# A change to a kernel

A Trainium2 kernel in raw Bass. Each change is traced through the code before it is run; then its result is given, and at the end why.

## The inputs

The reference program's inputs, by name, type and shape:

~~~text
x: float32 [100000, 96]
src: int32 [50000]
dst: int32 [50000]
edge_attr_32: float32 [50000, 32]
edge_attr_96: float32 [50000, 96]
L0_gnn_mW1: float32 [128, 96]
L0_gnn_mb1: float32 [96]
L0_gnn_mW2: float32 [96, 96]
L0_gnn_mb2: float32 [96]
L0_gnn_gW1: float32 [128, 96]
L0_gnn_gb1: float32 [96]
L0_gnn_gW2: float32 [96, 1]
L0_gnn_gb2: float32 [1]
L0_gnn_uW1: float32 [192, 96]
L0_gnn_ub1: float32 [96]
L0_gnn_uW2: float32 [96, 96]
L0_gnn_ub2: float32 [96]
L0_gnn_ln_g: float32 [96]
L0_gnn_ln_b: float32 [96]
L1_gnn_Wm1: float32 [192, 96]
L1_gnn_bm1: float32 [96]
L1_gnn_Wm2: float32 [96, 96]
L1_gnn_bm2: float32 [96]
L1_gnn_Wu1: float32 [192, 96]
L1_gnn_bu1: float32 [96]
L1_gnn_Wu2: float32 [96, 96]
L1_gnn_bu2: float32 [96]
L2_gnn_W: float32 [96, 96]
L2_gnn_b: float32 [96]
L3_gnn_W0: float32 [96, 96]
L3_gnn_b0: float32 [96]
L3_gnn_W1: float32 [96, 96]
L3_gnn_b1: float32 [96]
L3_gnn_W2: float32 [96, 96]
L3_gnn_b2: float32 [96]
~~~

## The kernel

This version passes the check below. Parts that the changes do not touch are left out, as marked.

~~~python
from contextlib import ExitStack
import concourse.bass as bass
from concourse import mybir
F32 = mybir.dt.float32
F16 = mybir.dt.float16
I32 = mybir.dt.int32
ALU = mybir.AluOpType
ACT = mybir.ActivationFunctionType
P = 128
D = 96
DA = 32
N = 100000
E = 50000
G = 4
GE = G * P
EG = 98
ET = EG * G
E_PAD = EG * GE
# ... lines 19 to 21 left out
HI, LO = 98, 1024
# ... lines 23 to 33 left out
    def __init__(self, sem, base=0):
        self.sem, self.base = sem, base
def need(eng, count, value):
    sem, base = (count.sem, count.base) if isinstance(count, Count) else (count, 0)
    if not isinstance(value, int) or value > 0:
        eng.wait_ge(sem, value + base)
class Group:
# ... lines 41 to 43 left out
    def shift(self, by):
        return Group(self.turn, self.c + by)
    def at(self, slots):
        return self.c % slots
    def use(self, slots):
        return self.c // slots if self.turn is None else self.turn * (UNROLL // slots) + self.c // slots
def landed(g, slots, dmas=1):
    return 16 * dmas * (g.use(slots) + 1)
def freed(g, slots, dmas=1):
    return 16 * dmas * g.use(slots)
def ended(n, slots, s, dmas=1):
# ... lines 55 to 57 left out
def pipelined(eng, n, stages):
    most = max(stage[1] for stage in stages)
    last = max([n + most] + [stage[2] for stage in stages if len(stage) > 2])
    first = (most + 2 * UNROLL - 1) // UNROLL * UNROLL
    turns = (n - 1 - first) // UNROLL
    def step(g):
        for stage, lag, *always in stages:
            if g.turn is not None or (always and g.c < always[0]) or (not always and 0 <= g.c - lag < n):
                stage(g.shift(-lag))
    for i in range(first):
        step(Group(None, i))
    with eng.Fori(0, turns) as turn:
        for c in range(UNROLL):
            step(Group(turn, first + c))
    for i in range(first + turns * UNROLL, last):
        step(Group(None, i))
def build(nc, a, out):
    with ExitStack() as ctx:
        def sb(name, shape, dt=F32):
            return ctx.enter_context(nc.sbuf_tensor(name, shape, dt))
        def sem(name):
            return ctx.enter_context(nc.semaphore(name))
        def dram(name, shape, dt=F32):
# ... lines 81 to 86 stand in the diff
        c1 = dram("c1", (E_PAD + 1, D))
        c2 = dram("c2", (E_PAD + 1, D))
        ident = sb("ident", [P, P])
        before = sb("before", [HI, HI])
# ... lines 91 to 93 left out
        home_i = sb("home_i", [HI, LO], I32)
        mw1 = sb("mw1", [D + DA, D])
# ... lines 96 to 101 stand in the diff
        wm2 = sb("wm2", [D + 1, D])
        wu1 = sb("wu1", [D, 2, D])
# ... lines 104 to 106 left out
        bias = sb("bias", [D, 5])
        rows = sb("rows", [P, 5, D])
# ... lines 109 to 114 stand in the diff
        src_at = sb("src_at", [P, ET])
        dst_at = sb("dst_at", [P, ET])
# ... lines 117 to 136 left out
        idx = sb("idx", [P, 6, 2, G], I32)
        idx_out = sb("idx_out", [P, 3, G], I32)
        got = sb("got", [P, 3, 2, GI, 2])
        xs = sb("xs", [P, 6, G, D])
        xd = sb("xd", [P, 6, G, D])
# ... lines 142 to 147 left out
        var = sb("var", [P, 3 * G])
# ... lines 149 to 152 left out
        res = sb("res", [P, 2, 3 * G])
        root1 = sb("root1", [P, 3 * G])
        rstd = sb("rstd", [P, 3, 3, G])
        nmr = sb("nmr", [P, 3, 3, G])
        scaled = sb("scaled", [P, 3, 2, G])
# ... lines 158 to 160 left out
        m1 = sb("m1", [D + 1, 2, GE])
        g1 = sb("g1", [D + 1, 2, GE])
        u1 = sb("u1", [D + 1, 2, GE])
        v1 = g1
# ... lines 165 to 175 stand in the diff
        yg = sb("yg", [P, 2, G, D])
        yx = sb("yx", [P, G, D])
        xb = sb("xb", [P, 3, G, D])
        dego = xb[0:HI, :, :, :].rearrange("p s c d -> p (s c d)")[:, 0:LO]
        xn = sb("xn", [P, 6, G, D])
        blk = xn[0:LB, 0:4, :, :].rearrange("p s c d -> p (s c d)").rearrange("p (k b e) -> p k b e", k=3, b=4)
        xo = sb("xo", [P, 3, G, D])
        oo = sb("oo", [P, 3, G, D])
        bank = [ctx.enter_context(nc.psum_tensor(f"bank{i}", [P, 512], F32)) for i in range(8)]
        def tok(b, w=D):
            return b[:, 0:G * w].rearrange("p (a c) -> p a c", c=w)
# ... lines 187 to 203 left out
        sp_turn = sem("sp_turn")
        nd_made = sem("nd_made")
# ... lines 206 to 211 stand in the diff
            made = {}
            for name in counts:
                made[name] = Count(sem(f"{tag}_{name}")) if after is None else \
                    Count(after[name].sem, after[name].base + after["n"] * after["counts"][name])
            for name, (many, dmas) in slots.items():
                made[name] = []
                for s in range(many):
                    if after is None:
                        made[name].append(Count(sem(f"{tag}_{name}{s}")))
                        continue
                    extra = 16 if name == "attr" and s == (EG - 1) % many else 0
                    last = after[name][s]
                    base = last.base + ended(after["n"], many, s, after["slots"][name][1]) + extra
                    made[name].append(Count(last.sem, base))
            for name in own:
                made[name] = Count(sem(f"{tag}_{name}"))
            return dict(made, n=n, counts=counts, slots=slots)
# ... lines 229 to 249 stand in the diff
            return g.turn is None and g.c == n - 1
        def node_view(t, first):
# ... lines 252 to 260 left out
        def _(sp):
            def load(dst, src):
                sp.dma_start(dst, src).then_inc(weights_in, 16)
# ... lines 264 to 266 left out
            for st, name in ((st_s, "src"), (st_d, "dst")):
                sp.dma_start(st[0:whole, :], a[name][0:whole * ET].rearrange("(p t) -> p t", t=ET)).then_inc(staged, 16)
                sp.dma_start(st[whole:whole + 1, 0:E - whole * ET],
                             a[name][whole * ET:E].rearrange("(p t) -> p t", p=1)).then_inc(staged, 16)
            sp.wait_ge(staged, 64)
            sp.dma_start(srcp.rearrange("(p t) -> p t", t=ET), st_s[:]).then_inc(scratch_out, 16)
            sp.dma_start(dstp[1:1 + E_PAD].rearrange("(p t) -> p t", t=ET), st_d[:]).then_inc(scratch_out, 16)
# ... lines 274 to 279 stand in the diff
            load(gw1[:], a["L0_gnn_gW1"][:, :])
            for w, name, b in ((mw2, "L0_gnn_mW2", "L0_gnn_mb2"), (gw2, "L0_gnn_gW2", "L0_gnn_gb2"),
# ... lines 282 to 294 left out
            for k, name in enumerate(("L0_gnn_ln_g", "L0_gnn_ln_b", "L3_gnn_b0", "L3_gnn_b1", "L3_gnn_b2")):
                load(rows[:, k, :], a[name].partition_broadcast(P))
# ... lines 297 to 302 stand in the diff
                .then_inc(info_out, 16)
            def dense_load(g):
                need(sp, dn["upd"], 4 * (g.j - 5))
                sp.sem_inc(sp_turn, 1)
                need(sp, dn["xb"], g.j - 5)
                sp.sem_inc(sp_turn, 1)
                sp.dma_start(xd[:, g.at(6), :, :], node_view(a["x"], node_start(g.j))).then_inc(dn["x_in"][g.at(6)].sem, 16)
            def dense_store_x1(g):
                need(sp, dn["upd"], 4 * (g.j + 1))
                if is_last_group(g, NG):
                    before = g.shift(-1)
# ... lines 314 to 317 left out
            def dense_store_x2(g):
# ... lines 319 to 321 left out
                if is_last_group(g, NG):
                    before = g.shift(-1)
# ... lines 324 to 330 left out
            def edge_phase(ph, t, last, behind):
                attr = a["edge_attr_32"] if ph is e0 else a["edge_attr_96"]
                into = hs[:, :, :, D:D + DA] if ph is e0 else drop[:, :, :, :]
                def edge_load(g):
                    s = g.at(3)
                    if ph is e0:
                        need(sp, ph["tr"], g.j - 2)
                        sp.sem_inc(sp_turn, 1)
# ... lines 339 to 349 stand in the diff
                        rest = E - first - full * P
                        sp.dma_start(into[:, s, 0:full, :], attr[first:first + full * P, :]
                                     .rearrange("(c p) d -> p c d", p=P)).then_inc(ph["attr"][s].sem, 16)
# ... lines 353 to 369 stand in the diff
                    source = e1 if k == 0 else conv[0]
                    for s in range(3):
                        need(sp, source["x_out"][s], ended(EG, 3, s))
# ... lines 373 to 389 stand in the diff
                def conv_store(g):
                    need(sp, ph["upd"], 2 * (g.j + 1))
                    sp.sem_inc(sp_turn, 1)
# ... lines 393 to 401 stand in the diff
                need(sp, conv[2]["x_out"][s], ended(EG, 3, s))
                need(sp, conv[3]["scattered"][s], ended(EG, 3, s, G))
# ... lines 404 to 406 left out
        def _(pool):
            nc.gpsimd.memset(ident[:], 0.0).then_inc(consts, 1)
            nc.gpsimd.memset(before[:], 0.0).then_inc(consts, 1)
# ... lines 410 to 440 left out
                    .then_inc(dn["xb"].sem, 1)
# ... lines 442 to 476 left out
                        .then_inc(ph["xb"].sem, 1)
# ... lines 478 to 513 left out
                                            neg_half[:, 0:1].broadcast_to([P, G]), ALU.pow).then_inc(ph["std"].sem, 1)
# ... lines 515 to 517 left out
        def _(act):
            def normed(into, x, b, q):
                for c in range(G):
                    ins = nc.scalar.activation(into[:, c, :], x[:, c, :], ACT.Relu, bias=nmr[:, b, q, c:c + 1],
                                               scale=rstd[:, b, q, c:c + 1])
                return ins
            def hot_rows(g):
                need(act, counted, g.j - 1)
                for which in range(2):
                    ins = nc.scalar.activation(apart[:, g.at(2), which, :], iota_hi[:], ACT.Square,
                                               bias=hi_of[:, which, bass.ds(g.j, 1)], scale=-1.0)
# ... lines 529 to 537 left out
                normed(hd[:, g.at(3), :, :], xd[:, g.at(6), :, :], g.at(3), 0).then_inc(dn["norm"].sem, 1)
# ... lines 539 to 542 left out
            def norm_y(g):
# ... lines 544 to 546 left out
                for c in range(G):
                    ins = nc.scalar.activation(yg[:, g.at(2), c, :], y[:, g.at(2), c, :], ACT.Identity,
                                               bias=nmr[:, b, 1, c:c + 1], scale=rstd[:, b, 1, c:c + 1])
# ... lines 550 to 554 left out
            def gelu1(g):
                need(act, dn["z1"], g.j + 1)
                need(act, dn["u1"], g.j - 1)
                nc.scalar.activation(u1[0:D, g.at(2), :], bank[1][0:D, :], ACT.Gelu, bias=bias[:, 2:3])\
                    .then_inc(dn["g1"].sem, 1)
            def evac2(g):
                need(act, dn["t2"], g.j + 1)
                need(act, dn["z2"], g.j - 1)
                nc.scalar.activation(hsT[0:D, g.at(2), :], bank[3][0:D, :], ACT.Copy).then_inc(dn["r2"].sem, 1)
            def relu2(g):
                need(act, dn["z2"], g.j + 1)
                need(act, dn["u2"], g.j - 1)
                nc.scalar.activation(v1[0:D, g.at(2), :], bank[4][0:D, :], ACT.Relu, bias=bias[:, 4:5])\
                    .then_inc(dn["g2"].sem, 1)
# ... lines 569 to 587 stand in the diff
                    b = g.shift(2).at(3)
                    need(act, ph["root"], ROOT * (g.j + 2 + 1))
# ... lines 590 to 593 left out
                    normed(hd[:, g.at(6), :, :], xd[:, g.at(6), :, :], b, 1).then_inc(ph["norm"].sem, 1)
                def evac(g):
# ... lines 596 to 599 left out
                    nc.scalar.activation(hdT[:, g.at(6), :], bank[1][0:D, :], ACT.Copy).then_inc(ph["trr"].sem, 1)
                def hidden(g):
                    need(act, ph["hid"], g.j + 1)
                    need(act, ph["tok"], g.j - 1)
                    if first:
                        nc.scalar.activation(m1[0:D, g.at(2), :], bank[2][0:D, :], ACT.Gelu, bias=bias[:, 0:1])
                        nc.scalar.activation(g1[0:D, g.at(2), :], bank[3][0:D, :], ACT.Gelu, bias=bias[:, 1:2])\
                            .then_inc(ph["act"].sem, 1)
# ... lines 608 to 634 stand in the diff
                def rows_in(g):
                    b = g.at(3)
                    need(act, ph["seg"], g.j - 1)
                    if k == 0:
                        need(act, ph["nmr"], g.j + 1)
                        normed(msg[:, g.at(2), :, 0:D], xs[:, g.at(6), :, :], b, 0).then_inc(ph["h"].sem, 1)
# ... lines 641 to 645 left out
                    for c in range(G):
                        if k == 1:
                            ins = nc.scalar.activation(msg[:, g.at(2), c, 0:D], xs[:, g.at(6), c, :], ACT.Relu,
                                                       bias=scaled[:, b, 1, c:c + 1], scale=scaled[:, b, 0, c:c + 1])
                        else:
                            ins = nc.scalar.activation(msg[:, g.at(2), c, 0:D], xs[:, g.at(6), c, :], ACT.Relu,
                                                       scale=now[:, g.at(6), 0, c:c + 1])
# ... lines 653 to 659 stand in the diff
            pe.wait_ge(consts, 7)
            for k in range(3):
# ... lines 662 to 681 left out
            def products(into, w, x, done):
                nc.tensor.matmul(into, w, x, start=True, stop=True).then_inc(done.sem, 1)
# ... lines 684 to 688 left out
                ins.then_inc(dn["t1"].sem, 1)
# ... lines 690 to 722 left out
            for ph in (e0, e1):
                first = ph is e0
                def tr(g):
# ... lines 726 to 734 left out
                    ins.then_inc(ph["tr"].sem, 1)
                def hid(g):
                    need(pe, ph["trr"], g.j + 1)
                    need(pe, ph["act"], g.j)
                    if first:
                        nc.tensor.matmul(bank[2][0:D, :], mw1[:], hsT[:, g.at(2), :], start=True, stop=True)
                        products(bank[3][0:D, :], gw1[:], hsT[:, g.at(2), :], ph["hid"])
                    else:
# ... lines 743 to 770 stand in the diff
                        .then_inc(ph["z"].sem, 1)
                def upd_u(g):
                    need(pe, ph["g"], g.j + 1)
                    need(pe, ph["upd"], 5 * (g.j - 1) + 1 if first else g.j)
                    for c in range(G):
                        ins = nc.tensor.matmul(tok(bank[7])[:, c, :], u1[:, g.at(2), c * P:(c + 1) * P],
# ... lines 777 to 804 stand in the diff
            nc.vector.memset(st_s[:], NO_NODE).then_inc(pad_set, 1)
            nc.vector.memset(st_d[:], NO_NODE).then_inc(pad_set, 1)
# ... lines 807 to 816 left out
            nc.vector.memset(aggT[:, 2, :], 0.0).then_inc(const_step, 1)
# ... lines 818 to 824 left out
            for k in range(3):
                dve.wait_ge(blk_t, k + 1)
                nc.vector.tensor_copy(cols[:, k, :], bank[0][:, 0:ET]).then_inc(col_step, 1)
# ... lines 828 to 833 stand in the diff
            nc.vector.tensor_scalar(out_at[:], cols[:, 1, :], -FAR, None, ALU.add)
            nc.vector.tensor_scalar(in_tab[:], cols[:, 1, :], 0.0, None, ALU.is_ge).then_inc(col_step, 1)
# ... lines 836 to 839 left out
            nc.vector.tensor_tensor(is_last[:], is_last[:], in_tab[:], ALU.mult).then_inc(col_step, 1)
# ... lines 841 to 844 left out
            nc.vector.tensor_tensor(out_at[:], out_at[:], is_last[:], ALU.mult).then_inc(col_step, 1)
# ... lines 846 to 874 left out
            def degree_roots(into, of, scratch, done):
                p, q, r, t = scratch
                v = nc.vector
                def then(ins, step):
                    ins.then_inc(done, 1)
                    dve.wait_ge(done, step)
# ... lines 881 to 889 left out
                then(v.scalar_tensor_tensor(out=into, in0=q, scalar=CUBE[2], in1=t, op0=ALU.add, op1=ALU.mult), 10)
            x_flat = [b[:, :, :, :].rearrange("p s c d -> p (s c d)") for b in (xs, xd, hd)]
# ... lines 892 to 897 stand in the diff
                    ins = nc.vector.bn_stats(stats[:, q, c, :], x[:, c, :])
                ins.then_inc(step.sem, 1)
                need(dve, step, at + 1)
                dve.sem_inc(dve_turn, 1)
# ... lines 902 to 905 left out
                dve.sem_inc(dve_turn, 1)
            def roots_of(ph, readers):
                def roots(g):
# ... lines 909 to 951 left out
            def update_y(step, g, hd_slot, u_bank, per, b, q):
                nc.vector.tensor_tensor(y[:, g.at(2), :, :], hd[:, hd_slot, :, :], tok(u_bank), ALU.add)\
                    .then_inc(step.sem, 1)
                need(dve, step, per * g.j + 1)
                moments(y[:, g.at(2), :, :], mv[:, b, q, :, :], q, step, per * g.j + 1)
            def update_x(ph, g, lag, per, q, into, shifted):
                b = g.shift(lag).at(3)
                need(dve, ph["root"], ROOT * (g.j + lag + 1))
                dve.sem_inc(dve_turn, 1)
                for c in range(G):
                    ins = nc.vector.scalar_tensor_tensor(out=yg[:, g.at(2), c, :], in0=y[:, g.at(2), c, :],
                                                         scalar=mv[:, b, q, c, 0:1], in1=rows[:, 0, :],
                                                         op0=ALU.subtract, op1=ALU.mult)
                ins.then_inc(ph["upd"].sem, 1)
                need(dve, ph["upd"], per * g.j + 4)
                for c in range(G):
                    ins = nc.vector.scalar_tensor_tensor(out=into[:, c, :], in0=yg[:, g.at(2), c, :],
                                                         scalar=rstd[:, b, q, c:c + 1], in1=shifted[:, c, :],
                                                         op0=ALU.mult, op1=ALU.add)
                ins.then_inc(ph["upd"].sem, 1)
# ... lines 972 to 985 left out
                    .then_inc(dn["upd"].sem, 1)
                need(dve, dn["upd"], 4 * g.j + 1)
                nc.vector.tensor_tensor(xn[:, g.at(6), :, :], yx[:], xb[:, g.at(3), :, :], ALU.add)\
                    .then_inc(dn["upd"].sem, 1)
# ... lines 990 to 1003 left out
                    .then_inc(dn["idx"].sem, 1)
# ... lines 1005 to 1011 left out
            def read_dense(g):
                done = ((dn["norm"], g.j - 2), (dn["norm_y"], g.j - 4), (dn["norm2"], g.j - 6))
# ... lines 1014 to 1024 left out
            nc.vector.tensor_scalar(in_tab[:], row_src[:], float(E_PAD), float(E_PAD + N), ALU.is_lt, ALU.mult)\
                .then_inc(idx_step, 1)
# ... lines 1027 to 1074 stand in the diff
                def take_idx(g):
                    s = g.at(6)
                    need(dve, ph["xs"][s], freed(g, 6, G))
                    need(dve, ph["xd"][s], freed(g, 6, G))
                    dve.sem_inc(dve_turn, 1)
                    nc.vector.tensor_copy(idx[:, s, 0, :], (src_at if first else row_src)[:, bass.ds(g.j * G, G)])
                    nc.vector.tensor_copy(idx[:, s, 1, :], (dst_at if first else row_dst)[:, bass.ds(g.j * G, G)])\
                        .then_inc(ph["idx"].sem, 1)
                def edge_moments(g):
# ... lines 1084 to 1086 left out
                    dve.sem_inc(dve_turn, 1)
# ... lines 1088 to 1090 left out
                    ins.then_inc(ph["mom"].sem, 1)
                    need(dve, ph["mom"], 2 * g.j + 1)
                    dve.sem_inc(dve_turn, 1)
                    for q in range(2):
                        for c in range(G):
# ... lines 1096 to 1116 stand in the diff
                        .then_inc(ph["upd"].sem, 1)
                def read_rows(g):
                    return ((ph["norm"], g.j - 4 if g.turn is not None else min(g.j - 4, EG)),)
                if not first:
                    for s in range(3):
# ... lines 1122 to 1134 stand in the diff
            for k, ph in enumerate(conv):
                m = D + 1 if k == 0 else D
                where = (row_src, row_src3, row_srcc, row_srcc)[k]
                before_ph = e1 if k == 0 else conv[k - 1]
                for s in range(3):
# ... lines 1140 to 1147 stand in the diff
                    need(dve, ph["h"], g.j - 5)
                    need(dve, ph["upd"], 2 * (g.j - 5))
                    dve.sem_inc(dve_turn, 1)
# ... lines 1151 to 1153 left out
                    nc.vector.tensor_copy(idx[:, s, 0, :], where[:, bass.ds(g.j * G, G)]).then_inc(ph["idx"].sem, 1)
                def row_moments(g):
                    need(dve, ph["xs"][g.at(6)], landed(g, 6, G))
                    dve.sem_inc(dve_turn, 1)
# ... lines 1158 to 1161 left out
                        .then_inc(ph["var"].sem, 1)
# ... lines 1163 to 1169 left out
                        .then_inc(ph["nmr"].sem, 1)
# ... lines 1171 to 1175 left out
                        .then_inc(ph["scaled"].sem, 1)
                def finish(g):
# ... lines 1178 to 1189 left out
                        nc.vector.tensor_copy(deg[:, bass.ds(g.j * G, G)], u[:, :, D]).then_inc(ph["upd"].sem, 1)
# ... lines 1191 to 1195 left out
                        ins.then_inc(ph["upd"].sem, 1)
# ... lines 1197 to 1202 left out
                    if k < 3:
                        ins.then_inc(ph["upd"].sem, 2)
                        return
                    ins.then_inc(ph["upd"].sem, 1)
                    nc.vector.tensor_copy(idx_out[:, o, :], out_at[:, bass.ds(g.j * G, G)])
                    need(dve, ph["upd"], 2 * g.j + 1)
# ... lines 1209 to 1219 stand in the diff
_INS = ['x', 'src', 'dst', 'edge_attr_32', 'edge_attr_96',
        'L0_gnn_mW1', 'L0_gnn_mb1', 'L0_gnn_mW2', 'L0_gnn_mb2', 'L0_gnn_gW1', 'L0_gnn_gb1', 'L0_gnn_gW2',
# ... lines 1222 to 1241 left out
~~~

## The check

Each version is built for the chip and then run in the instruction-level simulator with its race detector on. The run must end, and the outputs must be finite and agree with the reference within bounds. A version can fail by a data race, a semaphore race, a deadlock, NaN or inf, wrong values, a read of memory that it has not written, or a refusal by the build. The simulator fills memory that was never written with NaN and refuses most reads of bytes that still belong to an earlier tile.

## Change 1, to the kernel above

~~~diff
--- before.py
+++ after.py
@@ -81,6 +81,7 @@
             return nc.dram_tensor(name, shape, dt, kind="Internal").ap()
         srcp = dram("srcp", (E_PAD,), I32)
         dstp = dram("dstp", (E_PAD + 2,), I32)
+        goes_d = dram("goes_d", (E_PAD,))
         info_d = dram("info_d", (HI * LO, 2))
         t1 = dram("t1", (E_PAD + N, D))
         t2 = dram("t2", (E_PAD + N + E_PAD, D))
@@ -96,6 +97,7 @@
         gw1 = sb("gw1", [D + DA, D])
         mw2 = sb("mw2", [D + 1, D])
         gw2 = sb("gw2", [D + 1, 1])
+        gw2_wide = sb("gw2_wide", [D + 1, D])
         uw1 = sb("uw1", [D, 2, D])
         uw2 = sb("uw2", [D + 1, D])
         wm1 = sb("wm1", [D, 2, D])
@@ -109,6 +111,8 @@
         relu_b2 = sb("relu_b2", [P, D])
         st_s = sb("st_s", [P, ET], I32)
         st_d = sb("st_d", [P, ET], I32)
+        st_p = sb("st_p", [P, ET], I32)
+        st_goes = sb("st_goes", [P, ET])
         edge_pad = sb("edge_pad", [1, 2], I32)
         blk_i = sb("blk_i", [LB, 3, 4, P], I32)
         cols = sb("cols", [P, 3, ET])
@@ -165,11 +169,10 @@
         gate = sb("gate", [P, 2, 2, G])
         now = sb("now", [P, 6, 2, G])
         msg = sb("msg", [P, 2, G, D + 1])
-        same = sb("same", [P, 3, G, P])
-        iota_lo_i = same[:, 0:2, :, :].rearrange("p s c e -> p (s c e)").bitcast(I32)
-        goes_on = sb("goes_on", [P, 3, G, P])
-        minus_prev = sb("minus_prev", [P, 3, G])
-        dst_row = sb("dst_row", [P, 3, GE + 1], I32)
+        goes = sb("goes", [P, 3, GE])
+        iota_lo_i = goes[:, 0:2, :].rearrange("p s e -> p (s e)").bitcast(I32)
+        tanh_g = sb("tanh_g", [D, 2, GE])
+        msgT = sb("msgT", [D, 2, GE])
         drop = sb("drop", [P, 3, G, D])
         aggT = sb("aggT", [D + 1, 3, GE])
         y = sb("y", [P, 2, G, D])
@@ -206,6 +209,9 @@
         ns_made = sem("ns_made")
         dve_turn = sem("dve_turn")
         rows_ready = sem("rows_ready")
+        prev_in = sem("prev_in")
+        goes_made = sem("goes_made")
+        goes_out = sem("goes_out")
         idx_step = sem("idx_step")
         n_weights = [0]
         def Phase(tag, n, counts, slots, own=(), after=None):
@@ -229,21 +235,19 @@
         dn = Phase("dense", NG, dict(norm=1, mom=2, t1=1, r1=1, z1=1, g1=1, u1=1, upd=4, yu=3, t2=1, r2=1, z2=1, g2=1,
                                      u2=1, fin=1, norm2=1, norm_y=1, xb=1, oo=1, idx=1, kept=1),
                    dict(x_in=(6, 1), x1_out=(6, 1), x2_out=(3, 1), o_out=(3, 1), got=(3, 2 * GI)), ["root"])
-        e0 = Phase("edge", EG, dict(idx=1, mom=2, norm=1, same=2, on=2, tr=1, trr=1, hid=1, act=1, tok=1, msg=3, seg=1,
-                                    agg=G, z=1, g=1, u=1, upd=5, xb=1),
-                   dict(xs=(6, G), xd=(6, G), attr=(3, 1), dst=(3, 1), x_out=(3, 1)), ["root0"])
-        e1 = Phase("edge", EG, dict(e0["counts"], on=0, msg=1, upd=1, xb=0), e0["slots"], ["root1"], after=e0)
-        e0["by_act"], e1["by_act"] = True, False
+        e0 = Phase("edge", EG, dict(idx=1, mom=2, norm=1, tr=1, trr=1, hid=1, act=1, tok=1, gate=1, msg=1, seg=0,
+                                    agg=1, z=1, g=1, u=1, upd=5, xb=1),
+                   dict(xs=(6, G), xd=(6, G), attr=(3, 1), goes=(3, 1), x_out=(3, 1)), ["root0"])
+        e1 = Phase("edge", EG, dict(e0["counts"], gate=0, seg=1, upd=1, xb=0), e0["slots"], ["root1"], after=e0)
         e0["root"], e1["root"] = e0["root0"], e1["root1"]
         conv = []
         for k in range(4):
             conv.append(Phase(
-                "conv", EG, dict(idx=1, mom=2 if k < 2 else 0, var=k < 2, std=k < 2, nmr=k < 2, scaled=1 if k == 1 else 0, same=2, on=2 * (k < 2), h=1, seg=1,
-                                 agg=G, u=1, upd=2),
-                dict(xs=(6, G), dst=(3, 1), res=(6, 1 if k in (0, 3) else 0), x_out=(3, 1 if k < 3 else 0),
+                "conv", EG, dict(idx=1, mom=2 if k < 2 else 0, var=k < 2, std=k < 2, nmr=k < 2, scaled=1 if k == 1 else 0, h=1, seg=1,
+                                 agg=1, u=1, upd=2),
+                dict(xs=(6, G), goes=(3, 1), res=(6, 1 if k in (0, 3) else 0), x_out=(3, 1 if k < 3 else 0),
                      scattered=(3, G if k == 3 else 0)),
                 after=conv[k - 1] if k else None))
-            conv[k]["by_act"] = k < 2
         def node_start(j):
             return min(j * GE, N - GE) if isinstance(j, int) else j * GE
         def is_last_group(g, n):
@@ -274,6 +278,7 @@
             sp.dma_start(dstp[0:1].rearrange("(p t) -> p t", p=1), edge_pad[:, 0:1]).then_inc(scratch_out, 16)
             sp.dma_start(dstp[E_PAD + 1:E_PAD + 2].rearrange("(p t) -> p t", p=1), edge_pad[:, 1:2]).then_inc(scratch_out, 16)
             sp.wait_ge(scratch_out, 64)
+            sp.dma_start(st_p[:], dstp[0:E_PAD].rearrange("(p t) -> p t", t=ET)).then_inc(prev_in, 16)
             for k, flat in enumerate((srcp, dstp[1:1 + E_PAD], dstp[2:2 + E_PAD])):
                 sp.dma_start(blk_i[:, k, :, :], flat.rearrange("(b t p) -> t b p", t=LB, p=P)).then_inc(blocks_in, 16)
             load(mw1[:], a["L0_gnn_mW1"][:, :])
@@ -297,6 +302,8 @@
             sp.wait_ge(weights_in, 16 * n_weights[0])
             for c, k in ((c1, 2), (c2, 3)):
                 sp.dma_start(c[E_PAD:E_PAD + 1, :], rows[0:1, k, :]).then_inc(rows_ready, 16)
+            sp.wait_ge(goes_made, 1)
+            sp.dma_start(goes_d.rearrange("(p t) -> p t", t=ET), st_goes[:]).then_inc(goes_out, 16)
             sp.wait_ge(table_step, 7)
             sp.wait_ge(ns_made, 10)
             sp.dma_start(info_d.rearrange("(h l) c -> h (l c)", l=LO), info[:].rearrange("h l c -> h (l c)"))\
@@ -339,11 +346,8 @@
                     else:
                         need(sp, ph["msg"], g.j - 2)
                         sp.sem_inc(sp_turn, 1)
-                    need(sp, ph["same"], 2 * (g.j - 2))
+                    need(sp, ph["agg"], g.j - 2)
                     sp.sem_inc(sp_turn, 1)
-                    if ph["by_act"]:
-                        need(sp, ph["on"], 2 * (g.j - 2))
-                        sp.sem_inc(sp_turn, 1)
                     first = g.j * GE
                     if is_last_group(g, EG):
                         full = (E - first) // P
@@ -353,17 +357,16 @@
                         sp.dma_start(into[0:rest, s, full, :], attr[E - rest:E, :]).then_inc(ph["attr"][s].sem, 16)
                     else:
                         sp.dma_start(into[:, s, :, :], edge_view(attr, first)).then_inc(ph["attr"][s].sem, 16)
-                    sp.dma_start(dst_row[:, s, :], dstp[bass.ds(first, GE + 1)].partition_broadcast(P))\
-                        .then_inc(ph["dst"][s].sem, 16)
+                    sp.dma_start(goes[0:D, s, :], goes_d[bass.ds(first, GE)].partition_broadcast(D))\
+                        .then_inc(ph["goes"][s].sem, 16)
                 def edge_store(g):
                     need(sp, ph["upd"], last * (g.j + 1))
                     sp.sem_inc(sp_turn, 1)
                     sp.dma_start(edge_view(t, g.j * GE), xo[:, g.at(3), :, :]).then_inc(ph["x_out"][g.at(3)].sem, 16)
                 pipelined(sp, EG, [(edge_load, 1), (edge_store, behind)])
             need(sp, dn["t2"], NG)
-            edge_phase(e0, t1, 5, 9)
-            need(sp, e0["on"], 2 * EG)
-            sp.sem_inc(sp_turn, 1)
+            sp.wait_ge(goes_out, 16)
+            edge_phase(e0, t1, 5, 8)
             edge_phase(e1, t2, 1, 7)
             for k, ph in enumerate(conv):
                 if k in (0, 3):
@@ -373,17 +376,14 @@
                 if k == 0:
                     need(sp, e1["upd"], EG)
                 def conv_load(g):
-                    need(sp, ph["same"], 2 * (g.j - 2))
+                    need(sp, ph["agg"], g.j - 2)
                     sp.sem_inc(sp_turn, 1)
-                    if ph["by_act"]:
-                        need(sp, ph["on"], 2 * (g.j - 2))
-                        sp.sem_inc(sp_turn, 1)
                     if k in (0, 3):
                         sp.sem_inc(sp_turn, 1)
                         need(sp, ph["upd"], 2 * (g.j - 5))
                     sp.sem_inc(sp_turn, 1)
-                    sp.dma_start(dst_row[:, g.at(3), :], dstp[bass.ds(g.j * GE, GE + 1)].partition_broadcast(P))\
-                        .then_inc(ph["dst"][g.at(3)].sem, 16)
+                    sp.dma_start(goes[:, g.at(3), :], goes_d[bass.ds(g.j * GE, GE)].partition_broadcast(P))\
+                        .then_inc(ph["goes"][g.at(3)].sem, 16)
                     if k in (0, 3):
                         first = g.j * GE + (E_PAD + N if k == 3 else 0)
                         sp.dma_start(xd[:, g.at(6), :, :], edge_view(t2, first)).then_inc(ph["res"][g.at(6)].sem, 16)
@@ -393,9 +393,7 @@
                     t, first = ((t2, E_PAD + N), (c1, 0), (c2, 0))[k]
                     sp.dma_start(edge_view(t, g.j * GE + first), xo[:, g.at(3), :, :])\
                         .then_inc(ph["x_out"][g.at(3)].sem, 16)
-                need(sp, e1["same"] if k == 0 else conv[k - 1]["same"], 2 * EG)
-                if k in (1, 2):
-                    need(sp, conv[k - 1]["on"], 2 * EG)
+                need(sp, e1["agg"] if k == 0 else conv[k - 1]["agg"], EG)
                 pipelined(sp, EG, [(conv_load, 1)] + ([(conv_store, 7)] if k < 3 else []))
             for s in range(3):
                 need(sp, conv[1]["x_out"][s], ended(EG, 3, s))
@@ -569,19 +567,6 @@
             act.wait_ge(const_step, 1)
             act.wait_ge(weights_in, 16 * n_weights[0])
             pipelined(act, NG, [(gelu1, 1), (relu2, 5), (norm1, 0), (norm2, 4), (evac1, 0), (norm_y, 2), (evac2, 4)])
-            def goes_on_of(ph):
-                def carries(g):
-                    s = g.at(3)
-                    need(act, ph["same"], 2 * (g.j + 1))
-                    need(act, ph["agg"], G * (g.j - 2))
-                    for c in range(G):
-                        ins = nc.scalar.activation(goes_on[:, s, c, :], dst_row[:, s, 1 + c * P:1 + (c + 1) * P],
-                                                   ACT.Square, bias=minus_prev[:, s, c:c + 1])
-                    ins.then_inc(ph["on"].sem, 1)
-                    need(act, ph["on"], 2 * g.j + 1)
-                    nc.scalar.activation(goes_on[:, s, :, :], goes_on[:, s, :, :], ACT.Relu, bias=1.0, scale=-1.0)\
-                        .then_inc(ph["on"].sem, 1)
-                return carries
             for ph in (e0, e1):
                 first = ph is e0
                 def norms(g):
@@ -608,27 +593,18 @@
                     else:
                         nc.scalar.activation(m1[0:D, g.at(2), :], bank[2][0:D, :], ACT.Relu, bias=bias[:, 3:4])\
                             .then_inc(ph["act"].sem, 1)
-                def message(g):
-                    mg = tok(bank[4], D + 1)
+                def half_gate(g):
                     need(act, ph["tok"], g.j + 1)
-                    nc.scalar.activation(gate[:, g.at(2), 0, :], mg[:, :, D], ACT.Tanh, scale=0.5)\
-                        .then_inc(ph["msg"].sem, 1)
-                    need(act, ph["msg"], 3 * g.j + 1)
-                    nc.scalar.activation(gate[:, g.at(2), 1, :], gate[:, g.at(2), 0, :], ACT.Copy, scale=0.5, bias=0.5)\
-                        .then_inc(ph["msg"].sem, 1)
-                    need(act, ph["seg"], g.j - 1)
-                    need(act, ph["msg"], 3 * g.j + 2)
-                    for c in range(G):
-                        ins = nc.scalar.activation(msg[:, g.at(2), c, 0:D], mg[:, c, 0:D], ACT.Copy,
-                                                   scale=gate[:, g.at(2), 1, c:c + 1])
-                    ins.then_inc(ph["msg"].sem, 1)
+                    need(act, ph["msg"], g.j - 1)
+                    nc.scalar.activation(tanh_g[:, g.at(2), :], bank[5][0:D, :], ACT.Tanh, scale=0.5)\
+                        .then_inc(ph["gate"].sem, 1)
                 def update_act(g):
                     need(act, ph["z"], g.j + 1)
                     need(act, ph["u"], g.j - 1)
                     nc.scalar.activation(u1[0:D, g.at(2), :], bank[6][0:D, :], ACT.Gelu if first else ACT.Relu,
                                          bias=bias[:, 2:3] if first else bias[:, 4:5]).then_inc(ph["g"].sem, 1)
                 if first:
-                    pipelined(act, EG, [(norms, 2), (message, 4), (update_act, 6), (hidden, 3), (evac, 2), (goes_on_of(ph), 3)])
+                    pipelined(act, EG, [(half_gate, 4), (update_act, 5), (norms, 2), (hidden, 3), (evac, 2)])
                 else:
                     pipelined(act, EG, [(norms, 2), (evac, 2), (update_act, 5), (hidden, 2)])
             for k, ph in enumerate(conv):
@@ -653,7 +629,7 @@
                     ins.then_inc(ph["h"].sem, 1)
                 if k >= 2:
                     need(act, ph["idx"], 1)
-                pipelined(act, EG, [(rows_in, 3), (goes_on_of(ph), 2)] if k < 2 else [(rows_in, 3)])
+                pipelined(act, EG, [(rows_in, 3)])
         @block.tensor
         def _(pe):
             pe.wait_ge(weights_in, 16 * n_weights[0])
@@ -743,28 +719,26 @@
                         nc.tensor.matmul(bank[2][0:D, :], wm1[:, 0, :], hsT[0:D, g.at(2), :], start=True, stop=False)
                         nc.tensor.matmul(bank[2][0:D, :], wm1[:, 1, :], hdT[:, g.at(6), :], start=False, stop=True)\
                             .then_inc(ph["hid"].sem, 1)
-                def tokens(g):
+                def messages(g):
                     need(pe, ph["act"], g.j + 1)
-                    need(pe, ph["msg"], 3 * g.j if first else g.j)
-                    mg = tok(bank[4], D + 1)
-                    for c in range(G):
-                        ins = nc.tensor.matmul(mg[:, c, 0:D], m1[:, g.at(2), c * P:(c + 1) * P],
-                                               (mw2 if first else wm2)[:], start=True, stop=True)
-                        if first:
-                            ins = nc.tensor.matmul(mg[:, c, D:D + 1], g1[:, g.at(2), c * P:(c + 1) * P], gw2[:],
-                                                   start=True, stop=True)
+                    need(pe, ph["msg"], g.j)
+                    if first:
+                        nc.tensor.matmul(bank[5][0:D, :], gw2_wide[:], g1[:, g.at(2), :], start=True, stop=True)
+                        products(bank[4][0:D, :], mw2[:], m1[:, g.at(2), :], ph["tok"])
+                        return
+                    for c in range(G):
+                        ins = nc.tensor.matmul(tok(bank[4])[:, c, :], m1[:, g.at(2), c * P:(c + 1) * P], wm2[:],
+                                               start=True, stop=True)
                     ins.then_inc(ph["tok"].sem, 1)
-                def seg(g):
-                    need(pe, ph["msg"], 3 * (g.j + 1) if first else g.j + 1)
-                    need(pe, ph["same"], 2 * (g.j + 1))
-                    need(pe, ph["agg"], G * g.j)
-                    for c in range(G):
-                        ins = nc.tensor.matmul(bank[5][0:D, c * P:(c + 1) * P], msg[:, g.at(2), c, 0:D],
-                                               same[:, g.at(3), c, :], start=True, stop=True)
+                def turn_messages(g):
+                    need(pe, ph["msg"], g.j + 1)
+                    need(pe, ph["agg"], g.j)
+                    for c in range(G):
+                        ins = nc.tensor.transpose(bank[5][0:D, c * P:(c + 1) * P], msg[:, g.at(2), c, 0:D], ident[:])
                     ins.then_inc(ph["seg"].sem, 1)
                 def upd_z(g):
                     w = uw1 if first else wu1
-                    need(pe, ph["agg"], G * (g.j + 1))
+                    need(pe, ph["agg"], g.j + 1)
                     need(pe, ph["g"], g.j)
                     nc.tensor.matmul(bank[6][0:D, :], w[:, 0, :], hdT[:, g.at(6), :], start=True, stop=False)
                     nc.tensor.matmul(bank[6][0:D, :], w[:, 1, :], aggT[0:D, g.at(3), :], start=False, stop=True)\
@@ -777,28 +751,26 @@
                                                (uw2 if first else wu2)[:], start=True, stop=True)
                     ins.then_inc(ph["u"].sem, 1)
                 if first:
-                    pipelined(pe, EG, [(seg, 5), (tokens, 4), (upd_u, 7), (upd_z, 6), (hid, 3), (tr, 2)])
+                    pipelined(pe, EG, [(messages, 4), (upd_u, 6), (upd_z, 5), (hid, 3), (tr, 2)])
                 else:
-                    pipelined(pe, EG, [(seg, 4), (tokens, 3), (tr, 2), (upd_z, 5), (hid, 2), (upd_u, 5)])
+                    pipelined(pe, EG, [(turn_messages, 4), (messages, 3), (tr, 2), (upd_z, 5), (hid, 2), (upd_u, 5)])
                 need(pe, ph["upd"], (5 if first else 1) * EG)
             for k, ph in enumerate(conv):
                 m = D + 1 if k == 0 else D
-                def seg(g):
+                def turn_rows(g):
                     need(pe, ph["h"], g.j + 1)
-                    need(pe, ph["same"], 2 * (g.j + 1))
-                    need(pe, ph["agg"], G * (g.j - 1))
-                    for c in range(G):
-                        ins = nc.tensor.matmul(bank[g.at(2)][0:m, c * P:(c + 1) * P], msg[:, g.at(2), c, 0:m],
-                                               same[:, g.at(3), c, :], start=True, stop=True)
+                    need(pe, ph["agg"], g.j - 1)
+                    for c in range(G):
+                        ins = nc.tensor.transpose(bank[g.at(2)][0:m, c * P:(c + 1) * P], msg[:, g.at(2), c, 0:m], ident[:])
                     ins.then_inc(ph["seg"].sem, 1)
                 def apply_w(g):
-                    need(pe, ph["agg"], G * (g.j + 1))
+                    need(pe, ph["agg"], g.j + 1)
                     need(pe, ph["upd"], 2 * (g.j - 1))
                     for c in range(G):
                         ins = nc.tensor.matmul(tok(bank[2 + g.at(2)], m)[:, c, :], aggT[0:m, g.at(3), c * P:(c + 1) * P],
                                                w2[:] if k == 0 else w3[:, k - 1, :], start=True, stop=True)
                     ins.then_inc(ph["u"].sem, 1)
-                pipelined(pe, EG, [(seg, 4), (apply_w, 5)])
+                pipelined(pe, EG, [(turn_rows, 4), (apply_w, 5)])
                 need(pe, ph["upd"], 2 * EG)
         @block.vector
         def _(dve):
@@ -828,6 +800,9 @@
             dve.wait_ge(col_step, 3)
             nc.vector.tensor_scalar(src_at[:], cols[:, 0, :], 0.0, None, ALU.max)
             nc.vector.tensor_scalar(dst_at[:], cols[:, 1, :], 0.0, None, ALU.max)
+            dve.wait_ge(prev_in, 16)
+            nc.vector.tensor_tensor(st_goes[:], st_d[:], st_p[:], ALU.is_equal).then_inc(goes_made, 1)
+            dve.wait_ge(goes_made, 1)
             nc.vector.tensor_copy(st_s[:], cols[:, 0, :])
             nc.vector.tensor_copy(st_d[:], cols[:, 1, :])
             nc.vector.tensor_tensor(is_last[:], cols[:, 1, :], cols[:, 2, :], ALU.not_equal)
@@ -892,6 +867,8 @@
             degree_roots(info[:, :, 1], dego,
                          [b[0:HI, i * LO:(i + 1) * LO] for b in x_flat[0:2] for i in range(2)], ns_made)
             dve.wait_ge(weights_in, 16 * n_weights[0])
+            nc.vector.tensor_scalar(uw1[:, 1, :], uw1[:, 1, :], 0.5, None, ALU.mult)
+            nc.vector.tensor_copy(gw2_wide[:], gw2[:, 0:1].broadcast_to([D + 1, D]))
             nc.vector.tensor_scalar(relu_b2[:], rows[:, 4, :], 0.0, None, ALU.max).then_inc(idx_step, 1)
             def moments(x, into, q, step, at):
                 for c in range(G):
@@ -1027,48 +1004,17 @@
             dve.wait_ge(idx_step, 2)
             nc.vector.tensor_tensor(row_src3[:], row_src[:], in_tab[:], ALU.add).then_inc(idx_step, 1)
             dve.wait_ge(idx_step, 3)
-            def match_of(ph):
-                def match(g):
-                    s = g.at(3)
-                    need(dve, ph["dst"][s], landed(g, 3))
-                    need(dve, ph["seg"], g.j - 2)
-                    need(dve, ph["agg"], G * (g.j - 2))
+            def sums_of(ph, source, made, m, done):
+                def sums(g):
+                    s, before = g.at(3), (g.at(3) + 2) % 3
+                    need(dve, made, g.j + 1)
+                    need(dve, ph["goes"][s], landed(g, 3))
+                    need(dve, done, g.j - 2)
                     dve.sem_inc(dve_turn, 1)
-                    here = dst_row[:, s, 1:1 + GE].rearrange("p (c e) -> p c e", e=P)
-                    nc.vector.tensor_tensor(
-                        same[:, s, :, :], here,
-                        cols[:, 1, bass.ds(g.j * G, G)].unsqueeze(2).broadcast_to([P, G, P]),
-                        ALU.is_equal).then_inc(ph["same"].sem, 1)
-                    if not ph["by_act"]:
-                        nc.vector.tensor_tensor(
-                            goes_on[:, s, :, :], here,
-                            dst_row[:, s, 0:GE].rearrange("p (c e) -> p c e", e=P)[:, :, 0:1].broadcast_to([P, G, P]),
-                            ALU.is_equal).then_inc(ph["same"].sem, 1)
-                        return
-                    need(dve, ph["on"], 2 * (g.j - 2))
-                    dve.sem_inc(dve_turn, 1)
-                    nc.vector.tensor_scalar(
-                        minus_prev[:, s, :], dst_row[:, s, 0:GE].rearrange("p (c e) -> p c e", e=P)[:, :, 0],
-                        -1.0, None, ALU.mult).then_inc(ph["same"].sem, 1)
-                return match
-            def sums_of(ph, b, m, done):
-                def sums(g):
-                    s = g.at(3)
-                    need(dve, ph["seg"], g.j + 1)
-                    if ph["by_act"]:
-                        need(dve, ph["on"], 2 * (g.j + 1))
-                    else:
-                        need(dve, ph["same"], 2 * (g.j + 1))
-                    need(dve, done, g.j - 2)
-                    need(dve, ph["agg"], G * g.j)
-                    dve.sem_inc(dve_turn, 1)
-                    for c in range(G):
-                        carried = aggT[0:m, s, c * P - 1:c * P] if c else aggT[0:m, (s + 2) % 3, GE - 1:GE]
-                        if c:
-                            need(dve, ph["agg"], G * g.j + c)
-                        nc.vector.scalar_tensor_tensor(
-                            out=aggT[0:m, s, c * P:(c + 1) * P], in0=goes_on[0:m, s, c, :], scalar=carried,
-                            in1=b(g)[0:m, c * P:(c + 1) * P], op0=ALU.mult, op1=ALU.add).then_inc(ph["agg"].sem, 1)
+                    need(dve, ph["agg"], g.j)
+                    nc.vector.tensor_tensor_scan(aggT[0:m, s, :], goes[0:m, s, :], source(g),
+                                                 aggT[0:m, before, GE - 1:GE], ALU.mult, ALU.add)\
+                        .then_inc(ph["agg"].sem, 1)
                 return sums
             for ph in (e0, e1):
                 first = ph is e0
@@ -1096,21 +1042,27 @@
                             ins = nc.vector.bn_aggr(mv[:, b, q, c, :], stats[:, q, c, :])
                     ins.then_inc(ph["mom"].sem, 1)
                     need(dve, ph["mom"], 2 * g.j + 2)
+                def times_gate(g):
+                    need(dve, ph["gate"], g.j + 1)
+                    need(dve, ph["agg"], g.j - 1)
+                    nc.vector.scalar_tensor_tensor(out=msgT[:, g.at(2), :], in0=tanh_g[:, g.at(2), :], scalar=1.0,
+                                                   in1=bank[4][0:D, :], op0=ALU.add, op1=ALU.mult)\
+                        .then_inc(ph["msg"].sem, 1)
                 def times_drop(g):
                     need(dve, ph["tok"], g.j + 1)
                     need(dve, ph["attr"][g.at(3)], attr_landed(g))
                     need(dve, ph["seg"], g.j - 1)
-                    nc.vector.tensor_tensor(msg[:, g.at(2), :, 0:D], tok(bank[4], D + 1)[:, :, 0:D],
+                    nc.vector.tensor_tensor(msg[:, g.at(2), :, 0:D], tok(bank[4]),
                                             drop[:, g.at(3), :, :], ALU.mult).then_inc(ph["msg"].sem, 1)
                 def new_y(g):
                     need(dve, ph["u"], g.j + 1)
                     dve.sem_inc(dve_turn, 1)
-                    update_y(ph["upd"], g, g.at(6), bank[7], 5, g.shift(8).at(3), 2)
+                    update_y(ph["upd"], g, g.at(6), bank[7], 5, g.shift(7).at(3), 2)
                 def new_x(g):
                     need(dve, ph["x_out"][g.at(3)], freed(g, 3))
                     if first:
                         need(dve, ph["xb"], g.j + 1)
-                        update_x(ph, g, 8, 5, 2, xo[:, g.at(3), :, :], xn[:, g.at(6), :, :])
+                        update_x(ph, g, 7, 5, 2, xo[:, g.at(3), :, :], xn[:, g.at(6), :, :])
                         return
                     need(dve, ph["u"], g.j + 1)
                     nc.vector.tensor_tensor(xo[:, g.at(3), :, :], xd[:, g.at(6), :, :], tok(bank[7]), ALU.add)\
@@ -1122,13 +1074,13 @@
                         need(dve, e0["x_out"][s], ended(EG, 3, s))
                     nc.vector.memset(aggT[:, 2, GE - 1:GE], 0.0).then_inc(idx_step, 1)
                     dve.wait_ge(idx_step, 4)
-                sums = sums_of(ph, lambda g: bank[5], D, ph["z"])
-                roots = (roots_of(ph, read_rows), 0, EG + (8 if first else 2))
+                roots = (roots_of(ph, read_rows), 0, EG + (7 if first else 2))
                 if first:
-                    stages = [(take_idx, 0), (edge_moments, 2), (match_of(ph), 3), (new_y, 8), roots, (sums, 5), (new_x, 8)]
+                    sums = sums_of(ph, lambda g: msgT[:, g.at(2), :], ph["msg"], D, ph["z"])
+                    stages = [(take_idx, 0), (edge_moments, 2), (new_y, 7), roots, (times_gate, 4), (sums, 4), (new_x, 7)]
                 else:
-                    stages = [(take_idx, 0), (edge_moments, 2), roots, (match_of(ph), 2), (new_x, 6),
-                              (times_drop, 3), (sums, 4)]
+                    sums = sums_of(ph, lambda g: bank[5][0:D, :], ph["seg"], D, ph["z"])
+                    stages = [(take_idx, 0), (edge_moments, 2), roots, (new_x, 6), (times_drop, 3), (sums, 4)]
                 pipelined(dve, EG, stages)
                 need(dve, ph["z"], EG)
                 need(dve, ph["norm"], EG)
@@ -1140,8 +1092,6 @@
                     need(dve, before_ph["x_out"][s], ended(EG, 3, s))
                 nc.vector.memset(aggT[:, 2, GE - 1:GE], 0.0).then_inc(idx_step, 1)
                 dve.wait_ge(idx_step, 5 + k)
-                if k in (1, 2):
-                    need(dve, conv[k - 1]["on"], 2 * EG)
                 def take_idx(g):
                     s = g.at(6)
                     need(dve, ph["xs"][s], freed(g, 6, G))
@@ -1209,11 +1159,11 @@
                     nc.vector.scalar_tensor_tensor(out=xo[:, o, :, :], in0=y[:, g.at(2), :, :], scalar=0.0,
                                                    in1=xd[:, s, :, :], op0=ALU.max, op1=ALU.add)\
                         .then_inc(ph["upd"].sem, 1)
-                sums = sums_of(ph, lambda g: bank[g.at(2)], m, ph["u"])
+                sums = sums_of(ph, lambda g: bank[g.at(2)][0:m, :], ph["seg"], m, ph["u"])
                 stages = [(minus_mean, 3)] if k < 2 else []
                 stages += [(times_ns, 3)] if k == 1 else []
                 stages += [(row_moments, 2)] if k < 2 else []
-                pipelined(dve, EG, [(take_idx, 0)] + stages + [(match_of(ph), 2), (sums, 4), (finish, 5)])
+                pipelined(dve, EG, [(take_idx, 0)] + stages + [(sums, 4), (finish, 5)])
                 if k == 0:
                     need(dve, ph["upd"], 2 * EG)
                     degree_roots(nd[:], deg[:], [x_flat[2][:, i * ET:(i + 1) * ET] for i in range(4)], nd_made)
~~~

### Trace

1. Hunks in order.
- Declarations: DRAM `goes_d`; SBUF `gw2_wide`, `st_p`, `st_goes`, `goes`, `tanh_g`, `msgT`. `same`, `goes_on`, `minus_prev`, `dst_row` go; `iota_lo_i` moves onto `goes`.
- Semaphores `prev_in`, `goes_made`, `goes_out`; Phase counts lose `same`/`on`, gain `gate`; `agg` 1; slot `goes`.
- SP: `st_p` load, `goes_d` store, `goes` loads, new phase-end waits.
- ACT: `goes_on_of`, `message` go; `half_gate` reads bank 5.
- PE: `messages` (banks 4, 5), `turn_messages` (bank 5), `turn_rows` (banks 0, 1).
- DVE: `st_goes`, halved `uw1[:, 1, :]`, `gw2_wide`, `times_gate`, scan in `sums`; e0 lags 8 to 7.

2. Space. Removed per partition: 6144 + 6144 + 48 + 6156 = 18492 bytes. Added: 6144 + 4096 + 4096 + 384 + 1568 + 1568 = 17856. The kernel shrinks. `goes[:, 0:2, :]` gives 1024 elements = `LO`, so the view keeps its shape.

3. Is `st_goes` built from the right bytes? `st_d` holds edge p*392+t, and `dstp[1:1+E_PAD]` is written from it in that layout. `st_p` reads `dstp[0:E_PAD]`, so it holds the preceding destination. SP issues that load after `scratch_out` 64, which covers both `dstp` pads. DVE waits `prev_in` 16, compares, and waits `goes_made` before `tensor_copy(st_d[:], cols[:, 1, :])` overwrites. Node ids below 100000 stay exact in fp32 (below 2^24). `goes_d` is stored as "(p t)", the same layout, so the flat order is right.

4. Can the new setup waits lock? SP waits `goes_made` after loads and `weights_in`; DVE reaches the compare needing `col_step` and `prev_in`, both fed earlier. SP waits `goes_out` 16 before `edge_phase(e0, ...)`, so reads of `goes_d` follow its write.

5. Does the first `goes` DMA overwrite `iota_lo_i` while it is needed? Its reader is in left-out setup lines. SP has already passed `table_step` 7, `ns_made` 10 and `dn["t2"]` NG, which follow that setup and the counting. Nothing printed shows a late reader.

6. Who fills `goes`? In e0/e1 partitions 0..95, and `sums` reads `goes[0:m]` with m = 96. In conv all 128 are filled, and m is 97 or 96. Slot reuse: load j waits `agg` j-2, so sums(j-3) has finished. j=3 waits 1, j=50 waits 48, j=97 waits 95. `landed(g, 3)` matches one DMA per slot.

7. Phase boundary: the wait on `e0["on"]` is gone. e1 load 0 writes slot 0, last read by e0 sums(96). Its `need(..., -2)` is skipped. However, e0's last `edge_store` waits `upd` 5*98 = 490, produced by new_x(97) after new_y(97), which needs u, z and agg of 97. That orders it. e1 to conv0 and conv to conv wait `agg` EG explicitly.

8. Semaphore bases. e1 is `after=e0`: seg base 0 because e0's count is 0, and e0 never increments it. msg, tok, agg bases are 98: `times_gate`, the second matmul's `products`, and one scan increment once per group. `gate` is used only in e0. Conv increments `agg` once with count 1. The counts agree.

9. e0 data path. messages(j) waits `msg` j; times_gate(j-1) waits `gate` j first, so half_gate(j-1) has left bank 5 and bank 4 is read too. half_gate(j) waits `tok` j+1, on the bank 4 matmul, issued after the bank 5 one; the Trainium skill's TensorE page says matmuls complete in program order. tanh_g: half_gate(j) waits `msg` j-1, so times_gate(j-2) is done. msgT: times_gate(j) waits `agg` j-1, so sums(j-2) is done. hidden(j) waits `tok` j-1 before m1 and g1 are reused. DVE reads bank 4 while ACT uses other banks. Outputs are [96, 512] fp32, one whole bank, K = 97.

10. Bank 5 at the start of e0: messages(0) waits act 1, which leads through hid, tr, norm and root back to DVE's e0 instructions, after its dense work. Closed transitively.

11. Arithmetic. sigmoid(x)*m = 0.5(1+tanh(x/2))*m; `msgT` lacks 0.5, supplied by halved `uw1[:, 1, :]`. The scale commutes with the linear scan. DVE edits it after `weights_in`, and upd_z waits `agg`, a later DVE increment. Would dense use of that half break? The dense matmuls are left out; no printed line reads it there. `gw2_wide` repeats the gate column, bias row included, so every output row carries the gate.

12. Scan. state = goes*state + source; the initial value is aggT slot (s+2)%3, column 511. Group 0 takes slot 2, zeroed by memset; group 1 slot 0; group 97 (slot 1) takes slot 0. `need(dve, ph["agg"], g.j)` orders the carried scalar, and `done` j-2 frees the output slot from its reader j-3. Each edge now has a prefix sum where the old code had a chunk's whole segment sum. Does anything need it at a non-final edge? The old code was also incomplete for a segment continuing into the next chunk, and `is_last` compares with the next destination. The final edge has the same sum. Operands start at partition 0; in e1 and conv only one tensor is in PSUM, as the PSUM page allows.

13. Transposes. turn_rows: [128, m] to [m, 128], fp32 into fp32 PSUM, four disjoint column blocks; `agg` j-1 frees bank j%2. turn_messages waits `msg` j+1 and `agg` j. rows_in reuses msg after `seg` j-1. Ones column D passes through for the degree.

14. Lags and deadlock in e0. At iteration i DVE runs new_y(i-7), roots(i), times_gate(i-4), sums(i-4), new_x(i-7). half_gate(i-4) comes first in ACT's iteration and needs messages(i-4), first in PE's, which needs hidden(i-4) of ACT's i-1. upd_z(j) at PE j+5 needs sums(j) at DVE j+4; update_act(j) is ACT j+5; upd_u(j) PE j+6; new_y(j) DVE j+7. upd_u(j) also needs new_y(j-1), DVE j+6. All edges go backwards or to an earlier stage. mv slot shift(7) equals roots' i%3; new_x(97) needs root index 104, and `EG + 7` runs 0..104.

15. e1: DVE times_drop(i-3) needs messages(i-3), behind turn_messages(i-4), which needs times_drop(i-4) and sums(i-5), both DVE i-1. new_x(i-6) needs upd_u(i-6) at PE i-1. No cycle.

16. The riskiest new access is e1's first write into `goes` slot 0, closed by the `upd` 490 wait of `edge_store`. What remains open is left-out code for dense weights and the iota reader. The forecast is a pass.

Verdict before the run: it passes the check (chance of passing: 80 in 100).

### Result

The version passed the check. It also gave the right result on a Trainium2 chip.

## Why change 1 passed

A near version read memory that it had not written, or went out of bounds:

~~~text
RuntimeError: Attempt to read data for psum tensor bank4 (id: 5) accessed memory that's partially uninitialized
~~~

From that version to this one:

~~~diff
--- before.py
+++ after.py
@@ -1053,5 +1053,5 @@
                     need(dve, ph["attr"][g.at(3)], attr_landed(g))
                     need(dve, ph["seg"], g.j - 1)
-                    nc.vector.tensor_tensor(msg[:, g.at(2), :, 0:D], tok(bank[4], D + 1)[:, :, 0:D],
+                    nc.vector.tensor_tensor(msg[:, g.at(2), :, 0:D], tok(bank[4]),
                                             drop[:, g.at(3), :, :], ALU.mult).then_inc(ph["msg"].sem, 1)
                 def new_y(g):
~~~

The easiest place to break is the e1 message in bank 4. `messages` changes the writer from `mg = tok(bank[4], D + 1)`, 97 columns per chunk, to `tok(bank[4])[:, c, :]`, 96 columns per chunk, because the gate column has left. The reader must change with it, and `times_drop` does: `tok(bank[4])`. Writer and reader both cover columns 0 to 383 on 128 partitions.

The near version differs only in that line, `tok(bank[4], D + 1)[:, :, 0:D]`. Its chunk 3 covers columns 291 to 386, while e1 writes only up to 383. e0 fills `bank[4][0:D, :]`, partitions 0 to 95, so the "partially uninitialized" bytes of bank4 are likely in columns 384 to 386, somewhere within partitions 96 to 127; some earlier bank 4 writers are left out. Chunks 1 to 3 would also start 1 to 3 columns late, so the values would be wrong even if the bytes had been written (not run). The rule that a reader's view must match its writer's layout comes from the code; the refusal comes from the message. The kernel before the change was safe because both sides used `D + 1`.

The rest holds as well: `goes` reuse waits on `agg`, and the 0.5 missing from the gate is in the halved `uw1[:, 1, :]`.

The trace in hindsight. The forecast was right. Steps 7, 9, 11, 12 and 14 carry it: slot reuse between phases, bank 4 and 5 ordering in e0, the gate's factor, the scan's carry, and the lags. The trace did not compare the e1 writer's and reader's views of bank 4; step 15 orders `times_drop` after `messages` but does not look at the stride, and that is where the near version failed. Step 5 (the reader of `iota_lo_i`) and the dense use of `uw1` in step 11 rested on left-out lines; the pass leaves no visible fault there in the simulated run, and the chip result was right too.

To carry over. When a column is dropped from a PSUM layout, compare the chunk stride of every writer with that of every reader, and count the last column each one covers on every partition.
